# A change to a kernel

A Trainium2 kernel in raw Bass. Each change is traced through the code before it is run; then its result is given, and at the end why.

## The inputs

The reference program's inputs, by name, type and shape:

~~~text
x: float32 [128, 128, 128]
adj: float32 [128, 128, 128]
nodemask: float32 [128, 128]
L0_gnn_W1: float32 [5, 128, 256]
L0_gnn_b1: float32 [5, 256]
L0_gnn_W2: float32 [5, 256, 128]
L0_gnn_b2: float32 [5, 128]
L0_gnn_fusion_w: float32 [5]
L1_gnn_Wq: float32 [128, 128]
L1_gnn_Wk: float32 [128, 128]
L1_gnn_Wv: float32 [128, 128]
L1_gnn_Wo: float32 [128, 128]
L1_gnn_bo: float32 [128]
L2_gnn_W: float32 [128, 128]
L2_gnn_b: float32 [128]
L3_gnn_weight: float32 [5, 128, 128]
L3_gnn_w_ih: float32 [384, 128]
L3_gnn_w_hh: float32 [384, 128]
L3_gnn_b_ih: float32 [384]
L3_gnn_b_hh: float32 [384]
~~~

## The kernel

This version passes the check below. Parts that the changes do not touch are left out, as marked.

~~~python
from contextlib import ExitStack
import concourse.bass as bass
from concourse import mybir
F32 = mybir.dt.float32
F32R = mybir.dt.float32r
ALU = mybir.AluOpType
ACT = mybir.ActivationFunctionType
AX_X = mybir.AxisListType.X
P = 128
GB = 4
NG = 2
W = GB * P
HEADS, DH = 8, 16
NN, NS = 25, 32
GROUPS = [list(range(25)), [0, 1, 2, 3, 4, 5, 6, 7, 8], [0, 9, 10, 11, 12, 13, 14],
          [6, 7, 8, 12, 13, 14], [3, 4, 5, 9, 10, 11]]
NK = len(GROUPS)
PAIR = GB * NG
SLOT = [sum(len(nodes) for nodes in GROUPS[1:c]) for c in range(NK + 1)]
NM = SLOT[NK]
NC = NN + NM
RUNS = [[(0, 1, NN, NN, 0)], [(0, 1, 9, 9, 0)], [(0, 1, 1, 1, 9), (9, 1, 6, 6, 10)], [(6, 2, 6, 3, 16)], [(3, 2, 6, 3, 22)]]
LAYERS = 5
LN_EPS, ADJ_EPS = 1e-5, 1e-6
SCALE = float(DH) ** -0.5
BANKS = 4
PAIRS = GB // 2
PER = dict(
    l0_prep=11, l0_pow=1, sel_mm=1, nat2=1, y_mm=1, y_t=1, w1_mm=2, hid_t=2, z_mm=1, z_t=1, zt_mm=1, z_s=1,
    o_mm=1, o_relu=1, fused=2, fused_mm=NG, y1=NG,
    ln1=3 * NG, ln1_pow=NG, ln2=3 * NG, ln2_pow=NG, ln3=3 * NG, ln3_pow=NG, x1=NG, x2=NG,
    adjt_mm=NG, adj_t=NG, adj_te=NG, x1t_mm=NG, x1_t=NG, x1_b=NG, k_mm=NG, q_mm=NG, v_mm=NG, k_t=2 * NG, q_t=NG, v_p=NG,
    s_mm=PAIRS * NG, s_neg=BANKS * PAIRS * NG, e_act=BANKS * PAIRS * NG, et_mm=BANKS * PAIRS * NG, p_t=BANKS * PAIRS * NG,
    av_mm=PAIRS * NG, o_t=PAIRS * NG, u_mm=PAIRS * NG, den=PAIRS * NG, o_n=PAIRS * NG, ont_mm=NG, on_t=NG,
    wo_mm=NG, y2=NG,
    deg=3 * NG, deg_pow=NG, dinv=NG, x2t_mm=NG, x2_t=NG, t_mm=NG, t_b=NG, t_d=NG, a_mm=NG, a_relu=NG, y3=NG,
)
PER_GRU = dict(
    a_bin=1, nm3=1, x3=1, x3t_mm=1, h_first=1, h_mm=LAYERS - 1, h_tok=LAYERS - 1,
    agg_mm=LAYERS, agg_t=LAYERS, r_mm=LAYERS, hn_mm=LAYERS, in_mm=LAYERS, zg_mm=LAYERS,
    r_act=LAYERS, u_act=LAYERS, n_act=LAYERS, z_act=LAYERS, rv=LAYERS, rw=LAYERS, h_hi=LAYERS, h_lo=LAYERS, agg_hi=LAYERS, hd=LAYERS, he=LAYERS, h_new=LAYERS,
    f_mm=1, y4=1, ln4=3, ln4_pow=1, nm4=1, x4=1,
)
LAG = 3
MERGE = dict(
    tensor=("RBAARRBARRRBARAARBRARARRAAAARABAAARRRRBABRRBRRRARARBRARRRAABAAAAARRRRRBRRRARAABRRARRAABARRRA",
            "ARRABRRARRARRRRRBAAARAAARAAARRRRABARRBRAARRBBARARBARRARARRAAABARARRRRRRABARARBAARRARARABRR"),
    vector=("RRARBBBAARRARAARRABAARAARRRARAAAARARBBRRRRBRRRAAARAARARRBRBARRBRABRAAARARRRARABRRRRRAAARRRBA",
            "ARBARRARARRRAARRARBARAAARRAARABARRRAARRBRABRRRAABRARBARARAAAARRAARRBRRRRBRARRRARBRRAARRABA"),
    scalar=("RAARABARRRBBRRARARAARABARRARBAARAARRBBRBAAARRRRRRRARAAARRRARRRRRAAABBAARARBRRBAAAARRRRARBRRA",
            "RRAARRAARRBRARRAAARAARRRABRRAARAARBARRRAARBBRBRARRAABRRARRABRRRRAAAARRRABRAARARRABARABARRR"),
    gpsimd=("RARRARARRRRAAABBABAARBRAARRARAARRRRABRRRRRRAARRRARBRAABRAARARBAAARRBRRARRRRRRARARRABAAABBBAA",
            "AABRARRRRRRRAARRRAABRRRRRRBRABBARBAAARARAARRAAARRBRRRAARAARRRRRRBRAAAAAABAAARAAARRRRBRARBR"),
)
def attention_steps(half):
    at = (1, half)
    out = [(*at, "te", 0), (*at, "x1_t", 0), (*at, "qkv", 0)]
    for w in range(PAIRS):
        out += [(*at, "s", w)]
        for kind, j in (("max", 0), ("max", 1), ("t", 0), ("max", 2), ("t", 1), ("p", 0), ("max", 3), ("t", 2), ("p", 1),
                        ("t", 3), ("p", 2), ("p", 3)):
            out += [(*at, kind, BANKS * w + j)]
        out += [(*at, "a", w)]
    return out + [(*at, "u", 0), (*at, "u", 1), (*at, "on", 0), (*at, "wo", 0)]
def first_third_steps(half):
    end, last, pair = (1 - half, 1 - half), (2 - half, 1 - half), (0, 0)
    second = [(*last, "x2_t", 0), (*last, "l2_t", 0), (*last, "l2_agg", 0), (*end, "adj_t", 0), (*end, "l0_add", 0)]
    if half == 0:
        return [(*pair, "l0_deg", 0), (*last, "x2", 0), *second, (*pair, "l0_prep", 0), (*end, "x1", 0),
                (*pair, "l0_nat2", 0), (*pair, "l0_y", 0), (*pair, "l0_hid", 0), (*pair, "l0_hid", 1)]
    return [(*pair, "l0_z", 0), (*pair, "l0_zt", 0), (*pair, "l0_out", 0), (*last, "x2", 0), (*pair, "l0_fuse", 0),
            *second, (*end, "x1", 0)]
def gated_steps(half):
    this, other, new = (2, half), (3 - half, 1 - half), (2 - half, 1 - half)
    slots = [(*this, 0), (*other, 3), (*this, 1), (*other, 4), (*this, 2)]
    out = []
    for n, (lag, g, layer) in enumerate(slots):
        def step(kind):
            return lag, g, kind, layer
        if n == 0:
            out += [step("agg"), step("agg_lo")]
# ... lines 82 to 86 left out
        if n + 1 < len(slots):
            nxt = slots[n + 1]
            out += [(*nxt[:2], "turn", nxt[2]), step("in"), (*nxt[:2], "agg", nxt[2]), (*nxt[:2], "agg_lo", nxt[2]), step("z")]
        else:
            out += [step("in"), (*other, "end", 0), (*new, "bin", 0), (*new, "x3", 0), step("z"),
                    (*new, "begin", 0), (*other, "out", 0), step("h_new")]
    return out
def body_steps(merge):
    out = []
    for half in range(NG):
        threads = dict(A=iter(attention_steps(half)), B=iter(first_third_steps(half)), R=iter(gated_steps(half)))
        out += [(thread, *next(threads[thread])) for thread in merge[half]]
        assert all(next(left, None) is None for left in threads.values())
    return out
BODY = {engine: body_steps(merge) for engine, merge in MERGE.items()}
SLOTS = [(g, k) for thread, _, g, kind, k in BODY["tensor"] if kind == "agg"]
BEFORE = {slot: SLOTS[n - 1] for n, slot in enumerate(SLOTS)}
LAG_OF = {(g, k): lag for thread, lag, g, kind, k in BODY["tensor"] if kind == "agg"}
def gnn_stack_kernel(nc, x, adj, nodemask, W1, b1, W2, b2, fusion_w, Wq, Wk, Wv, Wo, bo, L2W, L2b,
                     Wl, w_ih, w_hh, b_ih, b_hh, out):
    NB = x.shape[0]
    ITERS = NB // (GB * NG)
    with ExitStack() as ctx:
        def sb(name, shape, dt=F32):
            return ctx.enter_context(nc.sbuf_tensor(name, shape, dt))
        def sem(name):
            return ctx.enter_context(nc.semaphore(name))
        S = {name: sem(name) for name in PER}
        SG = {name: [sem(f"{name}_g{g}") for g in range(NG)] for name in PER_GRU}
# ... lines 116 to 118 left out
        x_in = [sem(f"x_in{g}") for g in range(NG)]
        small_in = [sem(f"small_in{g}") for g in range(NG)]
        adj_in = [sem(f"adj_in{g}") for g in range(NG)]
        adjr_in = [sem(f"adjr_in{g}") for g in range(NG)]
        out_done = [sem(f"out_done{g}") for g in range(NG)]
        def wait(eng, name, it, k):
            eng.wait_ge(S[name], it * PER[name] + k)
        def wait_g(eng, name, g, it, k):
            eng.wait_ge(SG[name][g], it * PER_GRU[name] + k)
        def wait_before(eng, name, it, g):
            if it + g > 0:
                wait(eng, name, it + g - 1, PER[name] // NG * (NG - g))
        def program(eng, engine, steps, begun=()):
            for kind in begun:
                assert (0, kind) in [(lag, kind) for _, lag, g, kind, k in BODY[engine]]
            for it in range(ITERS + LAG):
                for thread, lag, g, kind, k in BODY[engine]:
                    if 0 <= it - lag < ITERS and not (it == 0 and kind in begun):
                        steps(it - lag, g, kind, k)
        ident = sb("ident", [P, P])
        ident_small = sb("ident_small", [P, NS])
        member = sb("member", [P, NK, NS])
        member_p = sb("member_p", [P, NK])
        member_x = sb("member_x", [P, NK, NS])
        block_p = sb("block_p", [P, GB])
        head_p = sb("head_p", [P, HEADS])
        slot_p = sb("slot_p", [P, 2])
        sel = sb("sel", [P, GB, NS])
# ... lines 147 to 149 left out
        stage = sb("stage", [P, 18, P])
        wT = sb("wT", [P, 18, P])
        WQ, WK, WV, WO, WL2, WHH, WIH, WL, MASK, BIAS = 0, 1, 2, 3, 4, 5, 8, 11, 16, 17
        comp_hi = sb("comp_hi", [P, LAYERS, 3 * P], F32R)
        comp_lo = sb("comp_lo", [P, LAYERS, 3 * P], F32R)
# ... lines 155 to 157 left out
        W2s = sb("W2s", [P, NK, 2, P])
        b1c = wT[:, BIAS, 0:2 * NK].rearrange("p (g h) -> p g h", h=2)
        b2c = wT[:, BIAS, 2 * NK:3 * NK]
        fw = sb("fw", [P, NK])
        fwx = sb("fwx", [P, NK])
# ... lines 163 to 202 left out
        y2 = [sb(f"y2_{g}", [P, GB, P]) for g in range(NG)]
# ... lines 204 to 206 left out
        xT = [sb("xT", [P, GB, P])] * NG
        x2T = [sb("x2T", [P, GB, P])] * NG
        qT = [sb("qT", [P, GB, P])] * NG
        km = [sb("km", [P, GB, 2, P])] * NG
        vp = [sb("vp", [P, GB, HEADS, NS])] * NG
# ... lines 212 to 214 left out
        o_ts = sb("o_ts", [P, PAIRS, 2, 2, P])
        den = sb("den", [P, PAIRS, 2, HEADS])
        o_ns = sb("o_ns", [P, GB, HEADS, DH])
        on_ts = sb("on_ts", [P, GB, P])
# ... lines 219 to 247 left out
        def bank(name):
            return ctx.enter_context(nc.psum_tensor(name, [P, 512], F32))
        Q = [bank(f"Q{j}") for j in range(BANKS)]
        M2, RT, RA, RB = (bank(n) for n in ("M2", "RT", "RA", "RB"))
        def cols(t):
            return t[:, :, :].rearrange("p b d -> p (b d)")
        def group_cols(t, c):
            if c == 0:
                return t[:, 0:PAIR * NN].rearrange("p (b n) -> p b n", b=PAIR)
            return t[:, PAIR * NN:PAIR * NC].rearrange("p (b n) -> p b n", b=PAIR)[:, :, SLOT[c]:SLOT[c + 1]]
        def group_slots(c):
            return slice(0, NN) if c == 0 else slice(NN + SLOT[c], NN + SLOT[c + 1])
        def per_graph(v):
            return v.unsqueeze(2).broadcast_to([P, GB, P])
# ... lines 262 to 264 left out
        WEIGHT_DMAS = 5 + 1 + 1 + 1 + 1 + 2
        BIAS_DMAS = 4
        FIRST_DMAS = 3
        def load_packed_x(eng, g, it):
            b0 = it * (NG * GB) + g * GB
            for b in range(GB):
                eng.dma_start(xs[g][NS * b:NS * b + NS, :], x[b0 + b, 0:NS, :]).then_inc(small_in[g], 16)
        def load_packed_adj(eng, g, it):
            b0 = it * (NG * GB) + g * GB
            for b in range(GB):
                eng.dma_start(adjc[NS * b:NS * b + NS, g, :], adj[b0 + b, 0:NS, 0:NS]).then_inc(small_in[g], 16)
        block = ctx.enter_context(nc.Block())
        @block.sync
        def _(sp):
# ... lines 279 to 297 left out
            def load_small(g, it):
                if it == 0:
                    return
                wait(sp, "y_mm", it - 1, 1)
                load_packed_adj(sp, g, it)
                load_packed_x(sp, g, it)
            def load(g, it):
                b0 = it * (NG * GB) + g * GB
                if g:
                    wait(sp, "adj_t", it, g)
                    wait(sp, "deg", it, 3 * g)
                elif it > 0:
                    wait(sp, "adj_t", it - 1, NG)
                    wait(sp, "deg", it - 1, 3 * NG)
                sp.dma_start(adjn[g][:, :, :], ar[:, b0:b0 + GB, :]).then_inc(adj_in[g], 16)
                if it > 0:
                    wait(sp, "x1", it - 1, g + 1)
                sp.dma_start(xin[g][:, :, :], xr[:, b0:b0 + GB, :]).then_inc(x_in[g], 16)
            def load_again(g, it):
                b0 = it * (NG * GB) + g * GB
                if it > 0:
                    wait_g(sp, "a_bin", g, it - 1, 1)
                sp.dma_start(adjr[g][:, :, :], ar[:, b0:b0 + GB, :]).then_inc(adjr_in[g], 16)
            def store(g, it):
                b0 = it * (NG * GB) + g * GB
                wait_g(sp, "x4", g, it, 1)
                sp.dma_start(outr[:, b0:b0 + GB, :], x4[g][:, :, :]).then_inc(out_done[g], 16)
            ORDER = [(0, 0, "small"), (0, 1, "small"), (3, 0, "store"), (2, 1, "again"), (0, 0, "load"),
# ... lines 326 to 341 left out
            for g in range(NG):
                sp.wait_ge(out_done[g], 16 * (ITERS + 1))
        @block.gpsimd
        def _(pool):
            n = [0]
            def after(ins):
                n[0] += 1
                ins.then_inc(w_pool, 1)
                pool.wait_ge(w_pool, n[0])
            after(pool.memset(stage[:, BIAS, :], 0.0))
            after(pool.memset(ident[:, :], 0.0))
            after(pool.affine_select(out=ident[:, :], in_=ident[:, :], compare_op=ALU.not_equal, fill=1.0,
                                     base=0, pattern=[[-1, P]], channel_multiplier=1))
            after(pool.memset(member[:, :, :], 0.0))
            for c, nodes in enumerate(GROUPS):
                a = 0
                while a < len(nodes):
# ... lines 359 to 362 left out
                    a = b + 1
            after(pool.memset(sel[:, :, :], 0.0))
            for c in range(1, NK):
                for first, runs, step, m, at in RUNS[c]:
                    after(pool.tensor_copy(
                        sel[:, :, at:at + runs * m].rearrange("p b (r n) -> p b r n", r=runs),
                        ident[:, :].rearrange("p (b n) -> p b n", b=GB)[:, :, first:first + runs * step]
                        .rearrange("p b (r n) -> p b r n", r=runs)[:, :, :, 0:m]))
            pool.memset(half_neg[:, :, :], -0.5).then_inc(consts_ready, 1)
            for t in (z_t, f_t, vp[0]):
                after(pool.memset(t[tuple([slice(None)] * len(t.shape))], 0.0))
            pool.memset(vp[0][:, :, :, DH:DH + 1], 1.0).then_inc(zeros_ready, 1)
            def root(v, r):
                return pool.tensor_tensor(r[:, :], v[:, :], half_neg[:, 0, 0:GB], ALU.pow)
            def steps(it, g, kind, k):
                if kind == "l0_deg":
                    wait(pool, "l0_prep", it, 5)
                    pool.tensor_tensor(cols(pow0), cols(deg0_s), cols(half_neg), ALU.pow).then_inc(S["l0_pow"], 1)
                elif kind == "l0_add":
                    wait(pool, "ln1", it, 3 * g + 3)
                    root(ve[g][0], rs[g][0]).then_inc(S["ln1_pow"], 1)
                elif kind == "adj_t":
                    wait(pool, "deg", it, 3 * g + 3)
                    root(deg_s[g], deg_p[g]).then_inc(S["deg_pow"], 1)
                elif kind == "te":
                    wait(pool, "adj_t", it, g + 1)
                    pool.tensor_scalar(cols(adjTe[g]), cols(adjT[g]), 1.0, ADJ_EPS, ALU.mult, ALU.add).then_inc(S["adj_te"], 1)
                elif kind == "x1_t":
                    wait(pool, "x1", it, g + 1)
                    wait_before(pool, "y2", it, g)
                    pool.tensor_tensor(x1b[g][:, :, :], x1[g][:, :, :], bo_row[:, :].unsqueeze(1).broadcast_to([P, GB, P]), ALU.add)\
                        .then_inc(S["x1_b"], 1)
                elif kind == "wo":
                    wait(pool, "ln2", it, 3 * g + 3)
                    root(ve[g][1], rs[g][1]).then_inc(S["ln2_pow"], 1)
                elif kind == "l2_t":
                    wait(pool, "t_b", it, g + 1)
                    wait(pool, "dinv", it, g + 1)
                    pool.tensor_tensor(t_d[:, :, :], t_b[:, :, :], per_graph(dinv[g][:, :]), ALU.mult).then_inc(S["t_d"], 1)
                elif kind == "l2_agg":
                    wait(pool, "ln3", it, 3 * g + 3)
                    root(ve[g][2], rs[g][2]).then_inc(S["ln3_pow"], 1)
                elif kind == "begin" or (kind == "turn" and k):
                    wait_g(pool, "h_hi", g, it, k + 1)
                    pool.tensor_tensor(h_lo[g][:, :], hT[g][:, :], h_hi[g][:, :], ALU.subtract).then_inc(SG["h_lo"][g], 1)
# ... lines 408 to 410 left out
                elif kind == "end":
                    wait_g(pool, "ln4", g, it, 3)
                    root(ve4[g], rs4[g]).then_inc(SG["ln4_pow"][g], 1)
            program(pool, "gpsimd", steps)
        @block.scalar
        def _(act):
            def normalise(o, y, r, n):
                for b in range(GB):
                    ins = act.activation(o[:, b, :], y[:, b, :], ACT.Identity, bias=n[:, b:b + 1], scale=r[:, b:b + 1])
                return ins
            for g in range(NG):
                load_packed_x(act, g, 0)
            act.wait_ge(w_prep, 2)
            act.activation(fw[:, :], fwx[:, :], ACT.Exp).then_inc(w_exp, 1)
            def steps(it, g, kind, k):
                n = GB * g + k
                if kind == "l0_y":
                    wait(act, "y_mm", it, 1)
                    act.activation(cols(y_t), M2[:, 0:PAIR * NC], ACT.Copy).then_inc(S["y_t"], 1)
                elif kind == "l0_hid":
                    if it == 0:
# ... lines 432 to 436 left out
                elif kind == "l0_z":
                    if it == 0:
                        act.wait_ge(zeros_ready, 1)
                    wait(act, "z_mm", it, 1)
                    act.activation(z_t[:, 0, :, 0:NN], M2[:, 0:PAIR * NN].rearrange("p (b n) -> p b n", b=PAIR), ACT.Copy)
                    act.activation(z_t[:, 1, :, 0:NM], M2[:, PAIR * NN:PAIR * NC].rearrange("p (b n) -> p b n", b=PAIR), ACT.Copy)\
                        .then_inc(S["z_t"], 1)
                elif kind == "l0_zt":
                    wait(act, "zt_mm", it, 1)
                    act.activation(z_s[:, :, :, :].rearrange("p c g d -> p (c g d)"), M2[:, :], ACT.Copy).then_inc(S["z_s"], 1)
                elif kind == "l0_out":
                    if it == 0:
                        act.wait_ge(w_fuse, 1)
                    wait(act, "o_mm", it, 1)
                    for c in range(NK):
                        to = f_t[:, 0:PAIR, 0:NN] if c == 0 else o_r[:, :, SLOT[c]:SLOT[c + 1]]
                        ins = act.activation(to, group_cols(M2, c), ACT.Relu, bias=fusion_b2[:, c:c + 1], scale=fusion[:, c:c + 1])
                    ins.then_inc(S["o_relu"], 1)
                elif kind == "adj_t":
                    wait(act, "adjt_mm", it, g + 1)
                    act.activation(cols(adjT[g]), M2[:, :], ACT.Copy).then_inc(S["adj_t"], 1)
                elif kind == "x1_t":
                    wait(act, "x1t_mm", it, g + 1)
                    act.activation(cols(xT[g]), Q[1][:, :], ACT.Copy).then_inc(S["x1_t"], 1)
                elif kind == "qkv":
                    wait(act, "k_mm", it, g + 1)
                    for i in range(2):
                        act.activation(km[g][:, :, i, :], Q[0][:, :].rearrange("p (b k) -> p b k", b=GB), ACT.Copy,
                                       scale=slot_p[:, i:i + 1]).then_inc(S["k_t"], 1)
                    wait(act, "q_mm", it, g + 1)
                    act.activation(cols(qT[g]), Q[2][:, :], ACT.Copy).then_inc(S["q_t"], 1)
                elif kind == "max":
                    wait(act, "s_neg", it, BANKS * PAIRS * g + k + 1)
                    j = k % BANKS
                    for c in range(4):
                        ins = act.activation(e_s[:, j, c, :], Q[j][:, c * P:(c + 1) * P], ACT.Exp, bias=s_ng[:, j, c:c + 1])
                    ins.then_inc(S["e_act"], 1)
                elif kind == "a":
                    wait(act, "av_mm", it, PAIRS * g + k + 1)
                    act.activation(o_ts[:, k, :, :, :].rearrange("p a h q -> p (a h q)"), Q[0][:, :], ACT.Copy).then_inc(S["o_t"], 1)
                elif kind == "on":
                    wait(act, "ont_mm", it, g + 1)
                    act.activation(cols(on_ts), Q[3][:, :], ACT.Copy).then_inc(S["on_t"], 1)
                elif kind == "x2_t":
                    wait(act, "x2t_mm", it, g + 1)
                    act.activation(cols(x2T[g]), M2[:, :], ACT.Copy).then_inc(S["x2_t"], 1)
                elif kind == "begin":
                    if it + g == 0:
                        act.wait_ge(w_evac, 7)
                    wait_g(act, "x3t_mm", g, it, 1)
                    act.activation(hT[g][:, :], RT[:, :], ACT.Copy).then_inc(SG["h_first"][g], 1)
                    wait_g(act, "h_first", g, it, 1)
                    act.activation(h_hi[g][:, :], hT[g][:, :], ACT.Copy).then_inc(SG["h_hi"][g], 1)
                elif kind == "turn" and k:
                    wait_g(act, "h_mm", g, it, k)
                    act.activation(cols(h_tok[g]), RT[:, :], ACT.Copy).then_inc(SG["h_tok"][g], 1)
                    wait_g(act, "h_new", g, it, k)
                    act.activation(h_hi[g][:, :], hT[g][:, :], ACT.Copy).then_inc(SG["h_hi"][g], 1)
                elif kind == "agg":
                    wait_g(act, "agg_mm", g, it, k + 1)
                    act.activation(agg_hi[g][:, :], RT[:, :], ACT.Copy).then_inc(SG["agg_hi"][g], 1)
                elif kind == "r":
                    wait_g(act, "r_mm", g, it, k + 1)
# ... lines 500 to 526 left out
        def _(dve):
            n = [0]
            def after(ins):
                n[0] += 1
                ins.then_inc(w_prep, 1)
                dve.wait_ge(w_prep, n[0])
            def moments(at, y, st, m, v):
                for b in range(GB):
                    ins = dve.bn_stats(st[:, b, :], y[:, b, :])
                at(ins, 1)
                for b in range(GB):
                    ins = dve.bn_aggr(m[:, b, :], st[:, b, :])
                at(ins, 2)
                at(dve.tensor_scalar(v[:, :], m[:, :, 1], LN_EPS, None, ALU.add), 3)
            def front_norm(it, g, j, y):
                name = f"ln{j}"
                def at(ins, k):
                    ins.then_inc(S[name], 1)
                    if k < 3:
                        wait(dve, name, it, 3 * g + k)
                moments(at, y, stats[j - 1], mv[g][j - 1], ve[g][j - 1])
            def last_norm(it, g):
                def at(ins, k):
                    ins.then_inc(SG["ln4"][g], 1)
                    if k < 3:
                        wait_g(dve, "ln4", g, it, k)
                moments(at, y4[g], stats4[g], mv4[g], ve4[g])
            def shift(o, m, r):
                return dve.scalar_tensor_tensor(o[:, :], m[:, :, 0], -1.0, r[:, :], ALU.mult, ALU.mult)
            def normalise(o, y, m, r):
                for b in range(GB):
                    ins = dve.tensor_scalar(o[:, b, :], y[:, b, :], m[:, b, 0:1], r[:, b:b + 1], ALU.subtract, ALU.mult)
                return ins
            def steps(it, g, kind, k):
# ... lines 561 to 563 left out
                    def then(ins):
                        done[0] += 1
                        ins.then_inc(S["l0_prep"], 1)
                        if done[0] < PER["l0_prep"]:
                            wait(dve, "l0_prep", it, done[0])
# ... lines 569 to 599 left out
                elif kind == "l0_fuse":
                    def add(c, run):
                        first, runs, step, m, at = RUNS[c][run]
                        o = f_t[:, 0:PAIR, first:first + runs * step].rearrange("p b (r n) -> p b r n", r=runs)[:, :, :, 0:m]
                        return dve.tensor_tensor(o, o, o_r[:, :, at:at + runs * m].rearrange("p b (r n) -> p b r n", r=runs), ALU.add)
                    wait(dve, "o_relu", it, 1)
                    add(1, 0)
# ... lines 607 to 624 left out
                    dve.tensor_tensor(deg_s[g][:, :], deg[g][:, :], deg_z[g][:, :], ALU.add).then_inc(S["deg"], 1)
                elif kind == "x1":
                    wait(dve, "ln1_pow", it, g + 1)
                    wait_before(dve, "x1t_mm", it, g)
                    wait_before(dve, "x1_b", it, g)
                    normalise(x1[g], xin[g], mv[g][0], rs[g][0]).then_inc(S["x1"], 1)
                elif kind == "x2":
                    wait(dve, "ln2_pow", it, g + 1)
                    normalise(x2[g], y2[g], mv[g][1], rs[g][1]).then_inc(S["x2"], 1)
                    wait(dve, "deg_pow", it, g + 1)
                    dve.scalar_tensor_tensor(dinv[g][:, :], deg[g][:, :], 0.0, deg_p[g][:, :], ALU.not_equal, ALU.mult)\
                        .then_inc(S["dinv"], 1)
                elif kind == "qkv":
                    wait(dve, "v_mm", it, g + 1)
                    dve.tensor_copy(vp[g][:, :, :, 0:DH], Q[3][:, :].rearrange("p (b h d) -> p b h d", b=GB, h=HEADS))\
                        .then_inc(S["v_p"], 1)
                elif kind == "max":
                    wait(dve, "s_mm", it, PAIRS * g + k // BANKS + 1)
                    j = k % BANKS
                    dve.tensor_reduce(s_ng[:, j, :], Q[j][:, :].rearrange("p (c k) -> p c k", c=4), AX_X, ALU.max, negate=True)\
                        .then_inc(S["s_neg"], 1)
                elif kind == "p":
                    wait(dve, "adj_te", it, g + 1)
                    wait(dve, "et_mm", it, BANKS * PAIRS * g + k + 1)
                    w, j = k // BANKS, k % BANKS
                    dve.tensor_tensor(p_s[:, j, :, :].rearrange("p (b h) q -> p b h q", b=2),
                                      Q[j][:, :].rearrange("p (b h q) -> p b h q", b=2, h=2),
                                      adjTe[g][:, 2 * w:2 * w + 2, :].unsqueeze(2).broadcast_to([P, 2, 2, P]), ALU.mult)\
                        .then_inc(S["p_t"], 1)
                elif kind == "u":
                    wait(dve, "u_mm", it, PAIRS * g + k + 1)
                    o4 = Q[1 + k][:, :].rearrange("p (a h d) -> p a h d", a=2, h=HEADS)
                    dve.reciprocal(den[:, k, :, :], o4[:, :, :, DH]).then_inc(S["den"], 1)
                    wait(dve, "den", it, PAIRS * g + k + 1)
                    dve.tensor_tensor(o_ns[:, 2 * k:2 * k + 2, :, :], o4[:, :, :, 0:DH],
                                      den[:, k, :, :].unsqueeze(3).broadcast_to([P, 2, HEADS, DH]), ALU.mult).then_inc(S["o_n"], 1)
                elif kind == "wo":
                    wait(dve, "x1_b", it, g + 1)
                    wait(dve, "wo_mm", it, g + 1)
                    dve.tensor_tensor(cols(y2[g]), Q[0][:, :], cols(x1b[g]), ALU.add).then_inc(S["y2"], 1)
                    wait(dve, "y2", it, g + 1)
                    front_norm(it, g, 2, y2[g])
                elif kind == "l2_t":
                    wait(dve, "t_mm", it, g + 1)
                    dve.tensor_tensor(t_b[:, :, :], M2[:, :].rearrange("p (b d) -> p b d", b=GB),
                                      l2b_row[:, :].unsqueeze(1).broadcast_to([P, GB, P]), ALU.add).then_inc(S["t_b"], 1)
                elif kind == "l2_agg":
                    wait(dve, "x2", it, g + 1)
                    wait(dve, "a_relu", it, g + 1)
                    dve.tensor_tensor(cols(y3[g]), cols(a_r), cols(x2[g]), ALU.add).then_inc(S["y3"], 1)
                    wait(dve, "y3", it, g + 1)
                    front_norm(it, g, 3, y3[g])
                elif kind == "bin":
                    dve.wait_ge(adjr_in[g], (it + 1) * 16)
                    dve.tensor_scalar(cols(a_bin[g]), cols(adjr[g]), 0.0, None, ALU.not_equal).then_inc(SG["a_bin"][g], 1)
                elif kind == "x3":
                    wait(dve, "ln3_pow", it, g + 1)
# ... lines 682 to 736 left out
            dve.wait_ge(w_mm, 1)
            dve.tensor_copy(wT[:, BIAS, :], RA[:, 0:P]).then_inc(w_evac, 1)
            dve.wait_ge(w_evac, 1)
            after(dve.tensor_tensor(fusion_b2[:, :], fusion[:, :], b2c, ALU.mult))
# ... lines 741 to 745 left out
            for i in range(5):
                dve.wait_ge(w_mm, i + 2)
                m = min(4, 17 - 4 * i)
                dve.tensor_copy(wT[:, 4 * i:4 * i + m, :].rearrange("p a b -> p (a b)"), [*Q, RT][i][:, 0:m * P]).then_inc(w_evac, 1)
            dve.wait_ge(w_evac, 6)
            after(dve.tensor_scalar(wT[:, WHH + 2, :], wT[:, WHH + 2, :], 0.5, None, ALU.mult))
            after(dve.tensor_scalar(wT[:, WQ, :], wT[:, WQ, :], SCALE, None, ALU.mult))
            after(dve.tensor_copy(whh_hi[:, :, :], wT[:, WHH:WHH + 3, :]))
            dve.tensor_tensor(whh_lo[:, :, :], wT[:, WHH:WHH + 3, :], whh_hi[:, :, :], ALU.subtract).then_inc(w_evac, 1)
            for i in range(LAYERS):
                dve.wait_ge(w_mm, 7 + i)
# ... lines 757 to 763 left out
        def _(pe):
            def turn(o, i, rows=P):
                return pe.transpose(o, i, ident[0:rows, 0:rows])
            def turn_weights():
                pe.wait_ge(w_in, 16 * WEIGHT_DMAS)
                for i in range(17):
                    ins = turn([*Q, RT][i // 4][:, (i % 4) * P:(i % 4 + 1) * P], stage[:, i, :])
                    if i % 4 == 3 or i == 16:
                        ins.then_inc(w_mm, 1)
            def multiply_weights():
                pe.wait_ge(w_evac, 6)
                for i in range(LAYERS):
                    pe.matmul([RA, RB, *Q][i][:, 0:3 * P], wT[:, WL + i, :], wT[:, WIH:WIH + 3, :].rearrange("p c f -> p (c f)"),
                              start=True, stop=True).then_inc(w_mm, 1)
            def gate(o, l, c, w, g, last, it=None):
                pairs = []
# ... lines 780 to 791 left out
            def slot_before(name, it, g, k):
                g2, k2 = BEFORE[g, k]
                back = LAG_OF[g2, k2] - LAG_OF[g, k] + (SLOTS.index((g, k)) == 0)
                if 0 <= it - back < ITERS:
                    wait_g(pe, name, g2, it - back, k2 + 1)
            def steps(it, g, kind, k):
                n = GB * g + k
                if kind == "l0_nat2":
                    wait(pe, "l0_prep", it, PER["l0_prep"])
                    if it > 0:
                        wait(pe, "y1", it - 1, NG)
# ... lines 803 to 831 left out
                elif kind == "l0_zt":
                    wait(pe, "z_t", it, 1)
                    for c in range(2):
                        for j in range(NG):
                            ins = turn(M2[:, (c * NG + j) * P:(c * NG + j + 1) * P],
                                       z_t[:, c, j * GB:(j + 1) * GB, :].rearrange("p b n -> p (b n)"))
                    ins.then_inc(S["zt_mm"], 1)
                elif kind == "l0_out":
                    wait(pe, "z_s", it, 1)
                    for j in range(NG):
                        pe.matmul(M2[:, j * GB * NN:(j + 1) * GB * NN], z_s[:, 0, j, :], nat[:, j, :, 0:NN], start=True, stop=True)
                        at = PAIR * NN + j * GB * NM
                        ins = pe.matmul(M2[:, at:at + GB * NM], z_s[:, 1, j, :], nat2[:, j, :, :].rearrange("p b n -> p (b n)"),
                                        start=True, stop=True)
                    ins.then_inc(S["o_mm"], 1)
                elif kind == "adj_t":
                    pe.wait_ge(adj_in[g], (it + 1) * 16)
                    if it == 0:
                        wait(pe, "o_relu", it, 1) if g == 0 else wait(pe, "y1", it, 1)
                    else:
                        wait(pe, "a_relu", it - 1, g + 1)
                    for q in range(GB):
                        ins = turn(M2[:, q * P:(q + 1) * P], adjn[g][:, q, :])
                    ins.then_inc(S["adjt_mm"], 1)
                elif kind == "l0_add":
                    wait(pe, "fused", it, 2)
                    wait(pe, "adj_t", it, g + 1)
                    for q in range(GB):
                        ins = turn(M2[:, q * P:(q + 1) * P], f_t[:, g * GB + q:g * GB + q + 4, :].rearrange("p b n -> p (b n)"))
                    ins.then_inc(S["fused_mm"], 1)
                elif kind == "x1_t":
                    if it + g == 0:
                        pe.wait_ge(w_evac, 8)
                    wait(pe, "x1", it, g + 1)
                    wait_before(pe, "o_n", it, g)
                    for q in range(GB):
                        ins = turn(Q[1][:, q * P:(q + 1) * P], x1[g][:, q, :])
                    ins.then_inc(S["x1t_mm"], 1)
                elif kind == "qkv":
                    wait(pe, "x1_t", it, g + 1)
                    wait_before(pe, "y2", it, g)
                    pe.matmul(Q[0][:, :], wT[:, WK, :], cols(xT[g]), start=True, stop=True).then_inc(S["k_mm"], 1)
                    pe.matmul(Q[2][:, :], wT[:, WQ, :], cols(xT[g]), start=True, stop=True).then_inc(S["q_mm"], 1)
                    wait_before(pe, "on_t", it, g)
                    for q in range(GB):
                        ins = pe.matmul(Q[3][:, q * P:(q + 1) * P], xT[g][:, q, :], wT[:, WV, :], start=True, stop=True)
                    ins.then_inc(S["v_mm"], 1)
                elif kind == "s":
                    if k == 0:
                        wait(pe, "k_t", it, 2 * g + 2)
                        wait(pe, "q_t", it, g + 1)
                        wait(pe, "v_p", it, g + 1)
                    else:
                        wait(pe, "p_t", it, BANKS * (PAIRS * g + k))
                        wait(pe, "o_t", it, PAIRS * g + k)
                    for b in range(2):
                        for j in range(BANKS):
                            r = slice(2 * DH * j, 2 * DH * (j + 1))
                            ins = pe.matmul(Q[j][:, 2 * P * b:2 * P * (b + 1)], qT[g][r, 2 * k + b, :],
                                            km[g][r, 2 * k + b, :, :].rearrange("p h k -> p (h k)"), start=True, stop=True)
                    ins.then_inc(S["s_mm"], 1)
                elif kind == "t":
                    wait(pe, "e_act", it, BANKS * PAIRS * g + k + 1)
                    j = k % BANKS
                    for c in range(4):
                        ins = turn(Q[j][:, c * P:(c + 1) * P], e_s[:, j, c, :])
                    ins.then_inc(S["et_mm"], 1)
                elif kind == "a":
                    wait(pe, "p_t", it, BANKS * (PAIRS * g + k + 1))
                    for b in range(2):
                        for h in range(HEADS):
                            c = b * 2 * P + (h // GB) * P
                            r = NS * (h % GB)
                            ins = pe.matmul(Q[0][r:r + NS, c:c + P], vp[g][:, 2 * k + b, h, :], p_s[:, h // 2, 2 * b + h % 2, :],
                                            start=True, stop=True)
                    ins.then_inc(S["av_mm"], 1)
                elif kind == "u":
                    wait(pe, "o_t", it, PAIRS * g + PAIRS)
                    for j in range(4):
                        ins = turn(Q[1 + k][:, j * P:(j + 1) * P], o_ts[:, k, j // 2, j % 2, :])
                    ins.then_inc(S["u_mm"], 1)
                elif kind == "on":
                    wait(pe, "o_n", it, PAIRS * g + PAIRS)
                    for j in range(GB):
                        ins = turn(Q[3][:, j * P:(j + 1) * P], o_ns[:, j, :, :].rearrange("p h d -> p (h d)"))
                    ins.then_inc(S["ont_mm"], 1)
                elif kind == "wo":
                    wait(pe, "on_t", it, g + 1)
                    for j in range(GB):
                        ins = pe.matmul(Q[0][:, j * P:(j + 1) * P], on_ts[:, j, :], wT[:, WO, :], start=True, stop=True)
                    ins.then_inc(S["wo_mm"], 1)
                elif kind == "x2_t":
                    wait(pe, "x2", it, g + 1)
                    if g == 0 and it + 1 < ITERS:
                        wait(pe, "o_relu", it + 1, 1)
                    for q in range(GB):
                        ins = turn(M2[:, q * P:(q + 1) * P], x2[g][:, q, :])
                    ins.then_inc(S["x2t_mm"], 1)
                elif kind == "l2_t":
                    wait(pe, "x2_t", it, g + 1)
                    for q in range(GB):
                        ins = pe.matmul(M2[:, q * P:(q + 1) * P], x2T[g][:, q, :], wT[:, WL2, :], start=True, stop=True)
                    ins.then_inc(S["t_mm"], 1)
                elif kind == "l2_agg":
                    wait(pe, "t_d", it, g + 1)
                    for q in range(GB):
                        ins = pe.matmul(M2[:, q * P:(q + 1) * P], adjT[g][:, q, :], t_d[:, q, :], start=True, stop=True)
                    ins.then_inc(S["a_mm"], 1)
                elif kind == "begin":
# ... lines 941 to 943 left out
                    for q in range(GB):
                        ins = turn(RT[:, q * P:(q + 1) * P], x3[g][:, q, :])
                    ins.then_inc(SG["x3t_mm"][g], 1)
                elif kind == "turn" and k:
                    wait_g(pe, "h_new", g, it, k)
                    slot_before("agg_t", it, g, k)
# ... lines 950 to 986 left out
            pe.wait_ge(bias_in, 16 * BIAS_DMAS)
            turn(RA[:, 0:P], stage[:, BIAS, :]).then_inc(w_mm, 1)
            steps(0, 0, "l0_nat2", 0)
            steps(0, 0, "l0_y", 0)
            program(pe, "tensor", steps, ("l0_nat2", "l0_y"))
_INS = ['x', 'adj', 'nodemask', 'L0_gnn_W1', 'L0_gnn_b1', 'L0_gnn_W2', 'L0_gnn_b2', 'L0_gnn_fusion_w', 'L1_gnn_Wq',
        'L1_gnn_Wk', 'L1_gnn_Wv', 'L1_gnn_Wo', 'L1_gnn_bo', 'L2_gnn_W', 'L2_gnn_b', 'L3_gnn_weight', 'L3_gnn_w_ih',
        'L3_gnn_w_hh', 'L3_gnn_b_ih', 'L3_gnn_b_hh']
def kernel(**inputs):
# ... lines 996 to 1001 left out
    for name in _INS:
        a = _np.ascontiguousarray(inputs[name])
        arrays[f"in_{name}_dram"] = a
        args.append(nc.dram_tensor(f"in_{name}_dram", a.shape, _mybir.dt.from_np(a.dtype), kind="ExternalInput").ap())
    args.append(nc.dram_tensor("out_0_dram", inputs["x"].shape, _mybir.dt.float32, kind="ExternalOutput").ap())
# ... lines 1007 to 1010 left out
~~~

## The check

Each version is built for the chip and then run in the instruction-level simulator with its race detector on. The run must end, and the outputs must be finite and agree with the reference within bounds. A version can fail by a data race, a semaphore race, a deadlock, NaN or inf, wrong values, a read of memory that it has not written, or a refusal by the build. The simulator fills memory that was never written with NaN and refuses most reads of bytes that still belong to an earlier tile. The race detector takes semaphore waits and drains, with what follows from them, as order. Queue order serves between TensorE's matmuls and transposes, except in the row-tile case below; on another engine it does not order a compute instruction's write after an earlier compute instruction's read, whatever the distance. It also counts as data races, when nothing orders them, two engines on one PSUM bank and 32-partition quadrant, reads included; two matmuls from different row tiles of one tiling mode into one bank and quadrant; and two Pool instructions in which different Q7 cores both read or both write the same 16 partitions, the cores being counted from each operand's start partition. A wait on an engine's compute instruction covers its earlier compute instructions. Most reads of SBUF or PSUM bytes last written under another tensor's name are refused, padding included.

## Change 1, to the kernel above

~~~diff
--- before.py
+++ after.py
@@ -43,25 +43,26 @@
 )
 LAG = 3
 MERGE = dict(
-    tensor=("RBAARRBARRRBARAARBRARARRAAAARABAAARRRRBABRRBRRRARARBRARRRAABAAAAARRRRRBRRRARAABRRARRAABARRRA",
-            "ARRABRRARRARRRRRBAAARAAARAAARRRRABARRBRAARRBBARARBARRARARRAAABARARRRRRRABARARBAARRARARABRR"),
-    vector=("RRARBBBAARRARAARRABAARAARRRARAAAARARBBRRRRBRRRAAARAARARRBRBARRBRABRAAARARRRARABRRRRRAAARRRBA",
-            "ARBARRARARRRAARRARBARAAARRAARABARRRAARRBRABRRRAABRARBARARAAAARRAARRBRRRRBRARRRARBRRAARRABA"),
-    scalar=("RAARABARRRBBRRARARAARABARRARBAARAARRBBRBAAARRRRRRRARAAARRRARRRRRAAABBAARARBRRBAAAARRRRARBRRA",
-            "RRAARRAARRBRARRAAARAARRRABRRAARAARBARRRAARBBRBRARRAABRRARRABRRRRAAAARRRABRAARARRABARABARRR"),
-    gpsimd=("RARRARARRRRAAABBABAARBRAARRARAARRRRABRRRRRRAARRRARBRAABRAARARBAAARRBRRARRRRRRARARRABAAABBBAA",
-            "AABRARRRRRRRAARRRAABRRRRRRBRABBARBAAARARAARRAAARRBRRRAARAARRRRRRBRAAAAAABAAARAAARRRRBRARBR"),
+    tensor=("RARBARARARBARARRABRARARARBARARARBRARARARBARARARBRARARABRARARARBRARARABRARARARBARRARABRARARABRAR",
+            "RARABRARARARBARRARARABRARARARBARRARARABRARARARBRARARARBARARARRABRARARARBARARARRABRARARARBARAR"),
+    vector=("RARBARARARBARARRABRARARARBARARARBRARARARBARARARBRARARABRARARARBRARARABRARARARBARRARABRARARABRAR",
+            "RARABRARARARBARRARARABRARARARBARRARARABRARARARBRARARARBARARARRABRARARARBARARARRABRARARARBARAR"),
+    scalar=("RARBARARARBARARRABRARARARBARARARBRARARARBARARARBRARARABRARARARBRARARABRARARARBARRARABRARARABRAR",
+            "RARABRARARARBARRARARABRARARARBARRARARABRARARARBRARARARBARARARRABRARARARBARARARRABRARARARBARAR"),
+    gpsimd=("RARBARARARBARARRABRARARARBARARARBRARARARBARARARBRARARABRARARARBRARARABRARARARBARRARABRARARABRAR",
+            "RARABRARARARBARRARARABRARARARBARRARARABRARARARBRARARARBARARARRABRARARARBARARARRABRARARARBARAR"),
 )
 def attention_steps(half):
-    at = (1, half)
-    out = [(*at, "te", 0), (*at, "x1_t", 0), (*at, "qkv", 0)]
+    at, after = (1, half), (1 - half, 1 - half)
+    out = []
     for w in range(PAIRS):
         out += [(*at, "s", w)]
         for kind, j in (("max", 0), ("max", 1), ("t", 0), ("max", 2), ("t", 1), ("p", 0), ("max", 3), ("t", 2), ("p", 1),
                         ("t", 3), ("p", 2), ("p", 3)):
             out += [(*at, kind, BANKS * w + j)]
         out += [(*at, "a", w)]
-    return out + [(*at, "u", 0), (*at, "u", 1), (*at, "on", 0), (*at, "wo", 0)]
+    return out + [(*after, "te", 0), (*after, "x1_t", 0), (*after, "k", 0), (*at, "u", 0), (*after, "q", 0), (*at, "u", 1),
+                  (*after, "v", 0), (*at, "on", 0), (*at, "wo", 0), (*after, "x1_b", 0)]
 def first_third_steps(half):
     end, last, pair = (1 - half, 1 - half), (2 - half, 1 - half), (0, 0)
     second = [(*last, "x2_t", 0), (*last, "l2_t", 0), (*last, "l2_agg", 0), (*end, "adj_t", 0), (*end, "l0_add", 0)]
@@ -128,6 +129,11 @@
         def wait_before(eng, name, it, g):
             if it + g > 0:
                 wait(eng, name, it + g - 1, PER[name] // NG * (NG - g))
+        def wait_next(eng, name, it, g):
+            if g + 1 < NG:
+                wait(eng, name, it, PER[name] // NG * (g + 2))
+            elif it + 1 < ITERS:
+                wait(eng, name, it + 1, PER[name] // NG)
         def program(eng, engine, steps, begun=()):
             for kind in begun:
                 assert (0, kind) in [(lag, kind) for _, lag, g, kind, k in BODY[engine]]
@@ -386,8 +392,9 @@
                     root(deg_s[g], deg_p[g]).then_inc(S["deg_pow"], 1)
                 elif kind == "te":
                     wait(pool, "adj_t", it, g + 1)
+                    wait_before(pool, "p_t", it, g)
                     pool.tensor_scalar(cols(adjTe[g]), cols(adjT[g]), 1.0, ADJ_EPS, ALU.mult, ALU.add).then_inc(S["adj_te"], 1)
-                elif kind == "x1_t":
+                elif kind == "x1_b":
                     wait(pool, "x1", it, g + 1)
                     wait_before(pool, "y2", it, g)
                     pool.tensor_tensor(x1b[g][:, :, :], x1[g][:, :, :], bo_row[:, :].unsqueeze(1).broadcast_to([P, GB, P]), ALU.add)\
@@ -458,13 +465,14 @@
                 elif kind == "x1_t":
                     wait(act, "x1t_mm", it, g + 1)
                     act.activation(cols(xT[g]), Q[1][:, :], ACT.Copy).then_inc(S["x1_t"], 1)
-                elif kind == "qkv":
+                elif kind == "k":
                     wait(act, "k_mm", it, g + 1)
                     for i in range(2):
-                        act.activation(km[g][:, :, i, :], Q[0][:, :].rearrange("p (b k) -> p b k", b=GB), ACT.Copy,
+                        act.activation(km[g][:, :, i, :], Q[2][:, :].rearrange("p (b k) -> p b k", b=GB), ACT.Copy,
                                        scale=slot_p[:, i:i + 1]).then_inc(S["k_t"], 1)
+                elif kind == "q":
                     wait(act, "q_mm", it, g + 1)
-                    act.activation(cols(qT[g]), Q[2][:, :], ACT.Copy).then_inc(S["q_t"], 1)
+                    act.activation(cols(qT[g]), Q[3][:, :], ACT.Copy).then_inc(S["q_t"], 1)
                 elif kind == "max":
                     wait(act, "s_neg", it, BANKS * PAIRS * g + k + 1)
                     j = k % BANKS
@@ -476,7 +484,7 @@
                     act.activation(o_ts[:, k, :, :, :].rearrange("p a h q -> p (a h q)"), Q[0][:, :], ACT.Copy).then_inc(S["o_t"], 1)
                 elif kind == "on":
                     wait(act, "ont_mm", it, g + 1)
-                    act.activation(cols(on_ts), Q[3][:, :], ACT.Copy).then_inc(S["on_t"], 1)
+                    act.activation(cols(on_ts), Q[1][:, :], ACT.Copy).then_inc(S["on_t"], 1)
                 elif kind == "x2_t":
                     wait(act, "x2t_mm", it, g + 1)
                     act.activation(cols(x2T[g]), M2[:, :], ACT.Copy).then_inc(S["x2_t"], 1)
@@ -634,9 +642,9 @@
                     wait(dve, "deg_pow", it, g + 1)
                     dve.scalar_tensor_tensor(dinv[g][:, :], deg[g][:, :], 0.0, deg_p[g][:, :], ALU.not_equal, ALU.mult)\
                         .then_inc(S["dinv"], 1)
-                elif kind == "qkv":
+                elif kind == "v":
                     wait(dve, "v_mm", it, g + 1)
-                    dve.tensor_copy(vp[g][:, :, :, 0:DH], Q[3][:, :].rearrange("p (b h d) -> p b h d", b=GB, h=HEADS))\
+                    dve.tensor_copy(vp[g][:, :, :, 0:DH], Q[1][:, :].rearrange("p (b h d) -> p b h d", b=GB, h=HEADS))\
                         .then_inc(S["v_p"], 1)
                 elif kind == "max":
                     wait(dve, "s_mm", it, PAIRS * g + k // BANKS + 1)
@@ -653,7 +661,7 @@
                         .then_inc(S["p_t"], 1)
                 elif kind == "u":
                     wait(dve, "u_mm", it, PAIRS * g + k + 1)
-                    o4 = Q[1 + k][:, :].rearrange("p (a h d) -> p a h d", a=2, h=HEADS)
+                    o4 = Q[2 + k][:, :].rearrange("p (a h d) -> p a h d", a=2, h=HEADS)
                     dve.reciprocal(den[:, k, :, :], o4[:, :, :, DH]).then_inc(S["den"], 1)
                     wait(dve, "den", it, PAIRS * g + k + 1)
                     dve.tensor_tensor(o_ns[:, 2 * k:2 * k + 2, :, :], o4[:, :, :, 0:DH],
@@ -863,24 +871,27 @@
                     if it + g == 0:
                         pe.wait_ge(w_evac, 8)
                     wait(pe, "x1", it, g + 1)
-                    wait_before(pe, "o_n", it, g)
+                    wait_before(pe, "p_t", it, g)
                     for q in range(GB):
                         ins = turn(Q[1][:, q * P:(q + 1) * P], x1[g][:, q, :])
                     ins.then_inc(S["x1t_mm"], 1)
-                elif kind == "qkv":
+                elif kind == "k":
                     wait(pe, "x1_t", it, g + 1)
-                    wait_before(pe, "y2", it, g)
-                    pe.matmul(Q[0][:, :], wT[:, WK, :], cols(xT[g]), start=True, stop=True).then_inc(S["k_mm"], 1)
-                    pe.matmul(Q[2][:, :], wT[:, WQ, :], cols(xT[g]), start=True, stop=True).then_inc(S["q_mm"], 1)
-                    wait_before(pe, "on_t", it, g)
+                    pe.matmul(Q[2][:, :], wT[:, WK, :], cols(xT[g]), start=True, stop=True).then_inc(S["k_mm"], 1)
+                elif kind == "q":
+                    wait(pe, "x1_t", it, g + 1)
+                    pe.matmul(Q[3][:, :], wT[:, WQ, :], cols(xT[g]), start=True, stop=True).then_inc(S["q_mm"], 1)
+                elif kind == "v":
+                    wait(pe, "x1_t", it, g + 1)
                     for q in range(GB):
-                        ins = pe.matmul(Q[3][:, q * P:(q + 1) * P], xT[g][:, q, :], wT[:, WV, :], start=True, stop=True)
+                        ins = pe.matmul(Q[1][:, q * P:(q + 1) * P], xT[g][:, q, :], wT[:, WV, :], start=True, stop=True)
                     ins.then_inc(S["v_mm"], 1)
                 elif kind == "s":
                     if k == 0:
                         wait(pe, "k_t", it, 2 * g + 2)
                         wait(pe, "q_t", it, g + 1)
                         wait(pe, "v_p", it, g + 1)
+                        wait_before(pe, "y2", it, g)
                     else:
                         wait(pe, "p_t", it, BANKS * (PAIRS * g + k))
                         wait(pe, "o_t", it, PAIRS * g + k)
@@ -907,13 +918,15 @@
                     ins.then_inc(S["av_mm"], 1)
                 elif kind == "u":
                     wait(pe, "o_t", it, PAIRS * g + PAIRS)
+                    wait_next(pe, "k_t" if k == 0 else "q_t", it, g)
                     for j in range(4):
-                        ins = turn(Q[1 + k][:, j * P:(j + 1) * P], o_ts[:, k, j // 2, j % 2, :])
+                        ins = turn(Q[2 + k][:, j * P:(j + 1) * P], o_ts[:, k, j // 2, j % 2, :])
                     ins.then_inc(S["u_mm"], 1)
                 elif kind == "on":
                     wait(pe, "o_n", it, PAIRS * g + PAIRS)
+                    wait_next(pe, "v_p", it, g)
                     for j in range(GB):
-                        ins = turn(Q[3][:, j * P:(j + 1) * P], o_ns[:, j, :, :].rearrange("p h d -> p (h d)"))
+                        ins = turn(Q[1][:, j * P:(j + 1) * P], o_ns[:, j, :, :].rearrange("p h d -> p (h d)"))
                     ins.then_inc(S["ont_mm"], 1)
                 elif kind == "wo":
                     wait(pe, "on_t", it, g + 1)
~~~

### Trace

1. Hunks in order.
- MERGE: all eight interleavings are replaced; `threads` A, B and R are picked in the new order on every engine.
- `attention_steps`: `te`, `x1_t`, `qkv` leave the head. `te`, `x1_t`, `k`, `q`, `v`, `x1_b` for `after = (1 - half, 1 - half)` go to the tail, mixed with `u`, `on`, `wo`.
- `wait_next`: new helper for the next group's semaphore value.
- gpsimd `te`: gains `wait_before(pool, "p_t", it, g)`. `x1_t` is renamed `x1_b`.
- scalar: `qkv` splits into `k` (from Q[2]) and `q` (from Q[3]); `on` reads Q[1].
- vector: `v` reads Q[1]; `u` reads Q[2 + k].
- tensor: `x1_t` waits for `p_t` in place of `o_n`; `k`, `q`, `v` write Q[2], Q[3], Q[1]. The `y2` wait moves to `s`, the `on_t` wait goes, and `u` and `on` gain `wait_next`.

2. Thread lengths, since `body_steps` asserts that each thread is used up. New A: 2 × (1 + 12 + 1) = 28, plus 10 at the tail = 38 (it was 35). B: half 0 has 13 steps, half 1 has 5 + 5 + 1 = 11. The old half-0 tensor string has 92 letters, 35 A and 13 B, so R is 44. The new half-0 string has 95 = 38 + 13 + 44. The new half-1 string has 93 = 38 + 11 + 44. The assertion is met. The body of `gated_steps` is partly left out, but its count follows from the old strings.

3. The order within a half. Each half's string is the same on the four engines, so one numbering of positions serves for all.
- Half 0, B at 4, 11, 18, 26, 33, 41, 48, 55, 63, 70, 78, 85, 92.
- Half 1, B at 5, 13, 22, 30, 39, 47, 55, 64, 72, 81, 89.
- Half 1, the last A positions: 67, 70 (A#28, A#29), then 73, 75, 77, 80 (A#30 to #33), 83, 85, 87, 90 (A#34 to #37), 92 (A#38). The A counts per ten letters are 4, 4, 4, 4, 4, 5, 4, 4, 4, 1 = 38.

Tail names: #29 `te`, #30 `x1_t`, #31 `k`, #32 `u` 0, #33 `q`, #34 `u` 1, #35 `v`, #36 `on`, #37 `wo`, #38 `x1_b`.

4. Does the moved `x1_t` come after the `x1` that it needs in half 0? Here `after` is (1, 1). `first_third_steps(0)` has `end = (1, 1)`, and `(*end, "x1", 0)` is its ninth B step, at position 63. The `adj_t` needed by `te` is the sixth, at 41. The tail's A#29 and later lie past 63: 28 A steps must go by first, and only A#28 or so is reached near 70. So lag and group match, and producer precedes consumer. Half 0 closes on that list.

5. The same question for half 1. Here `after` is (0, 0) and `end = (1 - half, 1 - half)` is also (0, 0). The B list is `l0_z, l0_zt, l0_out, x2, l0_fuse, *second, (*end, "x1", 0)`, so `x1` is B#11, at position 89. `adj_t` is B#9, at 72, and `l0_add` is B#10, at 81.

`te` (#29, at 70) waits on gpsimd for `adj_t`, which TensorE and ScalarE serve at 72. Those are other engines, and nothing in that wait needs gpsimd first, so `te` alone only delays.

`x1_t` (#30, at 73) on TensorE holds `wait(pe, "x1", it, g + 1)`. The only increment of `x1` is on VectorE: `normalise(x1[g], xin[g], mv[g][0], rs[g][0]).then_inc(S["x1"], 1)`, at position 89.

6. What does VectorE wait for before position 89? Its A#35, at 85, is `v` for the same (lag 0, group 0): `wait(dve, "v_mm", it, g + 1)`. `v_mm` is incremented only by TensorE's `v`, `ins.then_inc(S["v_mm"], 1)`, at position 85 of TensorE's stream, after `x1_t` at 73. Each engine has its own instruction stream and program counter, by the Trainium skill's architecture page, so a wait in a stream holds all later issue on it.

First trip, it = 0, half 1: lag 0 passes `0 <= it - lag < ITERS`, and none of these kinds is in `begun`. TensorE waits for `x1` ≥ 0 × 2 + 1 = 1, with `x1` at 0. Group 1's `x1` has lag 1, so it was skipped at trip 0, half 0. VectorE waits at 85 for `v_mm` ≥ 0 × 2 + 1 = 1, with `v_mm` at 0. VectorE's `x1` at 89 lies behind that wait, and TensorE's `v` at 85 behind the other. Neither can move.

7. Could another path release either? `x1` and `v_mm` are names in `PER`, and each shows one increment site. TensorE's prologue runs only `l0_nat2` and `l0_y` early. The old order had no such pair: `x1_t` stood at the head of half 0 of the next trip as (1, 0), after `x1` at the end of half 1. TensorE also stalls before `adj_t`'s transpose only if that came after 73; it is at 72, but `l0_add` at 81 comes after `x1_t`. VectorE's `ln1` moments for group 0 then need no further detail, since `v` already blocks `x1`.

There is a second knot. `x1` needs `ln1_pow`, from gpsimd's `l0_add` after `ln1`, and VectorE's `l0_add` step, partly left out, stands at 81 and would consume TensorE's `fused_mm`, issued at 81 behind the blocked `x1_t`. Even without `v`, that chain would loop if the unseen lines read `fused_mm`. The verdict does not need it.

8. The remaining places, briefly.
- Q[1] for `x1_t`: the last readers in the previous attention are `p` and `t` of bank 1, covered by `p_t`. Q[1] from the earlier `on` is followed by `wo`, and `on_t` was met before it.
- Q[2] and Q[3]: `k` and `q` write them after `p_t` was met, and `u` is held by `wait_next` on `k_t` or `q_t`.
- `wait_next("k_t")` for g = 0 asks for it × 4 + 2 × 2 = both groups' two increments, the right value; for g = 1 it asks (it + 1) × 4 + 2, also right.
- `on` writes Q[1] after `v_p` of the next group.
- `s` writes Q[0] after `y2` of the previous group, the reader of `wo`'s bank.
- Shared `qT`, `km`, `vp`: their readers `s` and `a` of the current group end before `u`; the ScalarE and VectorE writers follow TensorE's later `k_mm`, `q_mm`, `v_mm`, whose completion covers them.

The bank rotation is consistent.

9. Weighing. The bank moves and semaphore counts hold. The placement of half 1's tail does not: TensorE at `x1_t` waits for VectorE's `x1`, while VectorE stands at `v` waiting for TensorE's `v_mm`, in trip 0 and on every schedule. A hang is forecast, ahead of any value comparison.

Verdict before the run: it deadlocks (chance of passing: 3 in 100).

### Result

The version deadlocked.

~~~text
DeadlockException: Deadlock detected!
simulate(): machine quiescent with 50 timeline(s) still parked — deadlock:
  core 0 I-107: parked on SemWait { wait: SyncWait { sync_type: semaphore, id: 126, ant_name: Some("adj_t"), wait_mode: sem_ge_imm, wait_value: Some(2), wait_reg: None }, receive_overhead_ns: 0 }
  core 0 I-14341: parked on SemWait { wait: SyncWait { sync_type: semaphore, id: 123, ant_name: Some("x1"), wait_mode: sem_ge_imm, wait_value: Some(1), wait_reg: None }, receive_overhead_ns: 29 }
  core 0 I-1998: parked on SemWait { wait: SyncWait { sync_type: semaphore, id: 128, ant_name: Some("x1t_mm"), wait_mode: sem_ge_imm, wait_value: Some(1), wait_reg: None }, receive_overhead_ns: 8 }
[cut]
~~~

## Trying a fix

Trace steps 5 and 6 found this fault. "x1" with value 1 is TensorE's half-1 `x1_t` wait for group 0, "x1t_mm" with value 1 is ScalarE's copy behind it, and "adj_t" with value 2 is SP's next `load`, held downstream. The message is cut after these.

~~~diff
--- before.py
+++ after.py
@@ -45,11 +45,11 @@
 MERGE = dict(
     tensor=("RARBARARARBARARRABRARARARBARARARBRARARARBARARARBRARARABRARARARBRARARABRARARARBARRARABRARARABRAR",
-            "RARABRARARARBARRARARABRARARARBARRARARABRARARARBRARARARBARARARRABRARARARBARARARRABRARARARBARAR"),
+            "RARABRARARARBARRARBRAARARBRARABRRARARABRARARBRARARARBRAARBRARRABRARARBRAARARARRAARARARARAARAR"),
     vector=("RARBARARARBARARRABRARARARBARARARBRARARARBARARARBRARARABRARARARBRARARABRARARARBARRARABRARARABRAR",
-            "RARABRARARARBARRARARABRARARARBARRARARABRARARARBRARARARBARARARRABRARARARBARARARRABRARARARBARAR"),
+            "RARABRARARARBARRARBRAARARBRARABRRARARABRARARBRARARARBRAARBRARRABRARARBRAARARARRAARARARARAARAR"),
     scalar=("RARBARARARBARARRABRARARARBARARARBRARARARBARARARBRARARABRARARARBRARARABRARARARBARRARABRARARABRAR",
-            "RARABRARARARBARRARARABRARARARBARRARARABRARARARBRARARARBARARARRABRARARARBARARARRABRARARARBARAR"),
+            "RARABRARARARBARRARBRAARARBRARABRRARARABRARARBRARARARBRAARBRARRABRARARBRAARARARRAARARARARAARAR"),
     gpsimd=("RARBARARARBARARRABRARARARBARARARBRARARARBARARARBRARARABRARARARBRARARABRARARARBARRARABRARARABRAR",
-            "RARABRARARARBARRARARABRARARARBARRARARABRARARARBRARARARBARARARRABRARARARBARARARRABRARARARBARAR"),
+            "RARABRARARARBARRARBRAARARBRARABRRARARABRARARBRARARARBRAARBRARRABRARARBRAARARARRAARARARARAARAR"),
 )
 def attention_steps(half):
~~~

The half-1 strings still hold 38 A, 11 B and 44 R, with every R in place. B#9 to B#11 now stand at 58, 64 and 70, before `te` at 75 and `x1_t` at 77, so each wait traced looks back. Half 0 already had this order. Remaining risks are left-out waits tying B to R, and a buffer race in the tail that the deadlock hid; the printed bank and buffer waits look complete. Chance of passing: 82 in 100.

The patched version passed the check.

The run confirms the reordering; the patched version was not run on a chip. It cures the fault: `x1` of group 0 now precedes the tail that reads it, with no wait added or dropped. What it gives up is the interleaving of half 1's B steps with its last twelve A steps. All else of the change stays. Half 0 needed no mending, and the two risks that the forecast named did not show in this run.

## Why change 1 failed

The rule comes from the code: each engine issues its steps in its list's order, and a wait holds all that follows. A producer must therefore stand ahead of every step that its own engine cannot finish without the consumer. Before the change a boundary gave `x1` and `x1_t` that order, whatever the letters: the one between trips for group 0, the one between halves for group 1. A chip would hang too (not run): the Trainium skill's page on hangs names unsatisfiable waits.

The trace in hindsight. The forecast was right, and the cause is the real one; steps 5 and 6 decided it. Step 3 is false in "67, 70 (A#28, A#29)": A#28 stands at 68, which changes nothing. Step 9's "VectorE stands at `v`" is not shown by the message; step 7's `fused_mm` knot at 81 would be met first, but it rests on left-out lines, as that step says. That second knot is gone in the patched version as well, since `l0_add` now also precedes `x1_t`. Step 8 is false in calling `t` a reader of Q[1]: `turn(Q[j]...)` writes that bank, and its last reader is `p`, which `p_t` covers, so nothing changes. The bank rotation in step 8 is the same in the patched version, which passed.

To carry over. When steps of one thread are moved within hand-merged per-engine orders, count, for each half, the position of every producer against its consumer of the same group, and check whether the producer's engine waits earlier on something behind that consumer.
